# A change to a kernel

A Trainium2 kernel in raw Bass. Each change is traced through the code before it is run; then its result is given, and at the end why.

## The kernel

This version passes the check below. Parts that the changes do not touch are left out, as marked.

~~~python
from contextlib import ExitStack
import numpy as np
import concourse.bass as bass
from concourse import mybir
F32 = mybir.dt.float32
F32R = mybir.dt.float32r
F16 = mybir.dt.float16
BF16 = mybir.dt.bfloat16
I32 = mybir.dt.int32
ALU = mybir.AluOpType
ACT = mybir.ActivationFunctionType
AX = mybir.AxisListType
P = 128
TG = 4
GN = TG * P
# ... lines 16 to 19 left out
SLOT = 256
SLOTS = 39
LAMBDA_INIT = 0.8 - 0.6
class Names:
# ... lines 24 to 30 left out
    def sem(self, name):
        sem = self.nc.alloc_semaphore(f"{self.prefix}_{name}")
        self.sems.append(sem)
        return sem
    def sb(self, name, shape, dt):
        return self.ctx.enter_context(self.nc.sbuf_tensor(f"{self.prefix}_{name}", shape, dt))
    def ps(self, name, shape, dt):
        return self.ctx.enter_context(self.nc.psum_tensor(f"{self.prefix}_{name}", shape, dt))
# ... lines 39 to 45 left out
        self.engine, self.sem, self.per_round = engine, sem, per_round
# ... lines 47 to 58 left out
class ExpertWeights:
    def __init__(self, nc, ctx, w):
        self.w = w
        D, E = w["router_T"].shape
        NE, H = E + 1, w["w1"].shape[2]
        NC = H // P
        nm = Names(nc, ctx, "exp")
        self.up_hi = nm.sb("up_hi", [P, NE, 2, H], F16)
        self.up_lo = nm.sb("up_lo", [P, NE, 2, H], F16)
        self.down_hi = nm.sb("down_hi", [P, NE, NC, P], F16)
        self.down_lo = nm.sb("down_lo", [P, NE, NC, P], F16)
# ... lines 70 to 73 left out
        self.earlier = nm.sb("earlier", [P, P], F16)
        self.ones = nm.sb("ones", [P, P], F16)
# ... lines 76 to 80 left out
        self.xs = nc.dram_tensor("exp_xs", [rows, 2 * P], F16, kind="Internal").ap()
        self.ys = nc.dram_tensor("exp_ys", [SLOTS * SLOT, P], F32, kind="Internal").ap()
def sorted_moe(nc, tag, x, neghalf, made, ew, first_layer, x_loaded=None, later=None):
    w = ew.w
    E = ew.router_hi.shape[1]
    NE = E + 1
    H = ew.up_hi.shape[3]
    NC = H // P
    NT = x.shape[1] - TG
    NG = NT // TG
# ... lines 91 to 99 stand in the diff
        if first_layer:
            up = nm.sb("up", [P, NE, 2, H], F32)
            down = nm.sb("down", [P, NE, NC, P], F32)
            router = nm.sb("router", [P, E], F32)
            ident = nm.sb("ident", [P, P], F32)
            before = nm.sb("before", [P, P], F32)
        stats = nm.sb("stats", [P, NT, 6], F32)
        mv = nm.sb("mv", [P, NT, 2], F32)
        var = nm.sb("var", [P, NT], F32)
        rstd = nm.sb("rstd", [P, NT], F32)
        shift = nm.sb("shift", [P, NT], F32)
        xn = nm.sb("xn", [P, 2, TG, P], F32)
# ... lines 112 to 120 left out
        either = nm.sb("either", [P, NB, TB + 1, E], F16)
        base = nm.sb("base", [P, TB, E], F32)
# ... lines 123 to 127 left out
        run = nm.sb("run", [P, E], F32)
# ... lines 129 to 149 left out
        expert_tab = nm.sb("expert_tab", [P, SLOTS], I32)
# ... lines 151 to 156 left out
        y_sb = nm.sb("y_sb", [P, YR, J, P], F32)
        yg = nm.sb("yg", [P, 2, TG, 2, P], F32)
        t_ps = nm.ps("t_ps", [P, 2, 2 * GN], F16)
# ... lines 160 to 167 stand in the diff
        up_hi_done = nm.sem("up_hi_done")
        up_split = nm.sem("up_split")
        down_hi_done = nm.sem("down_hi_done")
        down_split = nm.sem("down_split")
# ... lines 172 to 176 left out
        shift_ready = nm.sem("shift_ready")
        xn_ready = nm.sem("xn_ready")
        xn_hi = nm.sem("xn_hi")
        xn_lo = nm.sem("xn_lo")
        xT_in_psum = nm.sem("xT_in_psum")
        xT_ready = nm.sem("xT_ready")
# ... lines 183 to 185 left out
        rows_ready = nm.sem("rows_ready")
# ... lines 187 to 204 left out
        y_ready = nm.sem("y_ready")
# ... lines 206 to 215 left out
        s_done = nm.sem("s_done")
        s_added = nm.sem("s_added")
        block = ctx.enter_context(nc.Block())
        @block.sync
        def _(sp):
# ... lines 221 to 240 left out
            def fetch_rows(s):
                row = sp.value_load(row_tab[0:1, s:s + 1], min_val=0, max_val=E * REGION + P * PAD - SLOT)
                if s >= XR:
                    sp.wait_ge(gT_in_psum, s - XR + 1)
                sp.dma_start(xg[:, s % XR], ew.xs[bass.ds(row, SLOT)].rearrange("(j p) d -> p j d", p=P)).then_inc(row_in[s % XR], 16)
            def store_rows(s):
                sp.wait_ge(y_ready, s + 1)
                sp.dma_start(ew.ys[s * SLOT:(s + 1) * SLOT].rearrange("(j p) d -> p j d", p=P), y_sb[:, s % YR]).then_inc(y_stored[s % YR], 16)
            sp.wait_ge(scattered, (2 * NT + 2) * 16)
# ... lines 250 to 260 stand in the diff
                pool.wait_ge(var_ready, g + 1)
                nc.gpsimd.tensor_tensor(rstd[:, g * TG:(g + 1) * TG], var[:, g * TG:(g + 1) * TG], neghalf[:, 0:TG],
                                        ALU.pow).then_inc(rstd_ready, 1)
            def scatter(b):
                pool.wait_ge(rows_ready, b + 1)
# ... lines 266 to 302 left out
        def _(a):
# ... lines 304 to 306 left out
            def normalise(g):
                a.wait_ge(shift_ready, g + 1)
                if g >= 2:
                    a.wait_ge(xn_lo, g - 1)
                for t in range(TG):
                    n = g * TG + t
                    last = nc.scalar.activation(xn[:, g % 2, t], x[:, n], ACT.Identity, bias=shift[:, n:n + 1], scale=rstd[:, n:n + 1])
                last.then_inc(xn_ready, 1)
                a.wait_ge(xn_ready, g + 1)
                nc.scalar.activation(xh[:, g * TG:(g + 1) * TG, 0], xn[:, g % 2], ACT.Copy).then_inc(xn_hi, 1)
            def keep_xT(g):
                a.wait_ge(xT_in_psum, g + 1)
                nc.scalar.activation(xT[:, g].rearrange("p a n -> p (a n)"), t_ps[:, g % 2], ACT.Copy).then_inc(xT_ready, 1)
            def gate_tanh(b):
                a.wait_ge(gap_ready, b + 1)
                nc.scalar.activation(tgap[:, b * TB:(b + 1) * TB], gap[:, b * TB:(b + 1) * TB], ACT.Tanh, scale=0.5).then_inc(tgap_ready, 1)
            def shared_act(g):
                for c in range(NC):
                    n = g * NC + c
# ... lines 326 to 333 stand in the diff
                    a.wait_ge(s_h, n + 1)
                    if n >= HR:
                        a.wait_ge(s_done, (n - HR) // NC + 1)
                    nc.scalar.activation(h_hi[:, n % HR], h[:, c], ACT.Copy).then_inc(s_hi, 1)
            order = [E] + list(range(E)) if first_layer else []
            for g in range(NG + 1):
                if g < NG:
# ... lines 341 to 346 stand in the diff
                    gate_tanh((g - 4) // 2)
# ... lines 348 to 357 stand in the diff
                    if s >= 2:
                        a.wait_ge(h_ready, s - 1)
                    nc.scalar.activation(act[:, s % 2], g_ps[:, s % 2], ACT.Silu).then_inc(act_ready, 1)
                if s >= 3:
                    n = s - 3
                    a.wait_ge(y_in_psum, n + 1)
                    if n >= YR:
                        a.wait_ge(y_stored[n % YR], 16 * (n // YR))
                    nc.scalar.activation(y_sb[:, n % YR].rearrange("p j d -> p (j d)"), o_ps[:, n % 2, 0:J * P], ACT.Copy).then_inc(y_ready, 1)
                if s < SLOTS:
                    a.wait_ge(h_ready, s + 1)
# ... lines 369 to 376 stand in the diff
            step.begin(0)
            def statistics(g):
                for t in range(g * TG, (g + 1) * TG):
                    last = nc.vector.bn_stats(stats[:, t], x[:, t])
                step(last, made)
                for t in range(g * TG, (g + 1) * TG):
                    last = nc.vector.bn_aggr(mv[:, t], stats[:, t])
                step(last)
                nc.vector.tensor_scalar(var[:, g * TG:(g + 1) * TG], mv[:, g * TG:(g + 1) * TG, 1], LN_EPS, None,
                                        ALU.add).then_inc(var_ready, 1)
            def shift_of(g):
                dve.wait_ge(rstd_ready, g + 1)
                tiles = slice(g * TG, (g + 1) * TG)
                nc.vector.scalar_tensor_tensor(shift[:, tiles], mv[:, tiles, 0], -1.0, rstd[:, tiles], ALU.mult,
                                               ALU.mult).then_inc(shift_ready, 1)
# ... lines 392 to 395 left out
            def first_of_equals(k, values, tiles):
                flat = "p t e -> p (t e)"
# ... lines 398 to 402 left out
            def route(b):
# ... lines 404 to 409 left out
                nc.vector.tensor_tensor(either[:, b, 0:TB], chosen[:, 0, tiles], chosen[:, 1, tiles], ALU.add).then_inc(either_ready, 1)
# ... lines 411 to 419 stand in the diff
                step(nc.vector.tensor_tensor(ends[:], run[:], ew.pad_of[:, 0:E], ALU.mult))
                step(nc.vector.tensor_reduce(end[:], ends[:], op=ALU.add, axis=AX.X))
                place, spare = ew.pad_of[:, E:E + 1], ew.pad_of[:, E + 1:E + 2]
                nc.vector.tensor_tensor(one_row[:], end[:], place, ALU.add)
                step(nc.vector.tensor_scalar(end_up[:], end[:], float(PAD - 1), None, ALU.add))
                step(nc.vector.tensor_scalar(end_up[:], end_up[:], PAD.bit_length() - 1, None, ALU.logical_shift_right))
                nc.vector.tensor_tensor(pad_rows[:, 0:1], end_up[:], place, ALU.add)
                nc.vector.tensor_tensor(to_spare[:], spare, one_row[:], ALU.subtract)
                step(nc.vector.tensor_scalar(covered[:], end_up[:], float(PAD), None, ALU.mult))
                step(nc.vector.tensor_tensor(covered[:], one_row[:], covered[:], ALU.is_ge))
                step(nc.vector.tensor_tensor(to_spare[:], to_spare[:], covered[:], ALU.mult))
                nc.vector.tensor_tensor(pad_rows[:, 1:2], one_row[:], to_spare[:], ALU.add).then_inc(pads_ready, 1)
            def make_tables():
# ... lines 433 to 455 left out
            def gates():
                dve.wait_ge(tgap_ready, NB)
                nc.vector.tensor_scalar(gate[:, 0], tgap[:], 0.25, 0.25, ALU.mult, ALU.add)
                step(nc.vector.tensor_scalar(gate[:, 1], tgap[:], -0.25, 0.25, ALU.mult, ALU.add))
# ... lines 460 to 465 stand in the diff
                    dve.wait_ge(s_act, n + 1)
                    dve.wait_ge(s_u, n + 1)
                    if n >= 2:
                        dve.wait_ge(s_lo, n - 1)
                    nc.vector.tensor_tensor(h[:, c], act[:, c], u_ps[:, c], ALU.mult).then_inc(s_h, 1)
            def shared_low(g):
                for c in range(NC):
                    n = g * NC + c
                    dve.wait_ge(s_hi, n + 1)
                    if n >= HR:
                        dve.wait_ge(s_done, (n - HR) // NC + 1)
                    nc.vector.tensor_tensor(h_lo[:, n % HR], h[:, c], h_hi[:, n % HR], ALU.subtract).then_inc(s_lo, 1)
# ... lines 478 to 484 stand in the diff
                    dve.wait_ge(u_ready, s - 1)
                nc.vector.tensor_copy(xgT[:, s % 2].rearrange("p a n -> p (a n)"), t_ps[:, s % 2, 0:2 * SLOT]).then_inc(gT_ready, 1)
# ... lines 487 to 494 left out
            if first_layer:
# ... lines 496 to 501 left out
                nc.vector.tensor_tensor(ew.router_lo[:], router[:], ew.router_hi[:], ALU.subtract).then_inc(router_split, 1)
            nc.vector.tensor_copy(run[:], ew.region[:])
            shift_of(0)
            order = [E] + list(range(E)) if first_layer else []
            for g in range(NG + 4):
                if g + AHEAD < NG:
                    statistics(g + AHEAD)
                if g >= 3 and g % 2 and (g - 3) // 2 < NB:
                    route((g - 3) // 2)
                if g < NG:
                    low(g)
                    if g + 1 < NG:
                        shift_of(g + 1)
                if g >= 3 and g % 2 and (g - 3) // 2 < NB:
# ... lines 516 to 536 stand in the diff
                    keep_gT(s + 1)
                dve.wait_ge(act_ready, s + 1)
                dve.wait_ge(u_ready, s + 1)
                if s >= 2:
# ... lines 541 to 556 stand in the diff
                    for t in range(TG):
                        n = k * TG + t
                        last = nc.vector.scalar_tensor_tensor(x[:, n], yg[:, k % 2, t, i], gate[:, i, n:n + 1], x[:, n], ALU.mult, ALU.add)
                        last.then_inc(x_added, 1)
# ... lines 561 to 567 stand in the diff
                pe.wait_ge(xn_lo, g + 1)
                if g >= 2:
                    pe.wait_ge(xT_ready, g - 1)
# ... lines 571 to 574 left out
                last.then_inc(xT_in_psum, 1)
            def router_product(g):
                pe.wait_ge(xT_ready, g + 1)
                for t in range(TG):
                    cols = slice(t * P, (t + 1) * P)
                    out = r_ps[:, g // 2, (g % 2) * TG + t]
                    parts = [(0, ew.router_hi), (0, ew.router_lo), (1, ew.router_hi)]
                    for i, (part, r) in enumerate(parts):
                        last = nc.tensor.matmul(out, xT[:, g, part, cols], r[:], start=(i == 0), stop=(i == 2))
                last.then_inc(logits_in_psum, 1)
# ... lines 585 to 594 stand in the diff
                for c in range(NC):
                    n = g * NC + c
                    for which, ps, done in ((0, g_ps, s_g), (1, u_ps, s_u)):
                        if n >= 2:
                            pe.wait_ge(s_act if which == 0 else s_h, n - 1)
                        cols = slice(c * P, (c + 1) * P)
                        for i, (wt, part) in enumerate(((ew.up_hi, 0), (ew.up_hi, 1), (ew.up_lo, 0))):
                            last = nc.tensor.matmul(ps[:, c], wt[:, E, which, cols], xT[:, g, part], start=(i == 0), stop=(i == 2))
# ... lines 603 to 617 stand in the diff
            def transpose_rows(s):
                pe.wait_ge(row_in[s % XR], 16 * (s // XR + 1))
                if s >= 2:
                    pe.wait_ge(gT_ready, s - 1)
                for part in range(2):
                    for j in range(J):
                        c0 = part * SLOT + j * P
# ... lines 625 to 632 stand in the diff
                        pe.wait_ge(act_ready if which == 0 else h_ready, s - 1)
                    for c in range(NC):
                        for i, (wt, part) in enumerate(((ew.up_hi, 0), (ew.up_hi, 1), (ew.up_lo, 0))):
                            lhs = wt[:, bass.ds(e, 1), which, c * P:(c + 1) * P].rearrange("p a b -> p (a b)")
# ... lines 637 to 642 stand in the diff
                if s >= 2:
                    pe.wait_ge(y_ready, s - 1)
                for j in range(J):
                    n = 0
                    for c in range(NC):
                        cols = slice(c * SLOT + j * P, c * SLOT + (j + 1) * P)
# ... lines 649 to 654 left out
            pe.wait_ge(router_split, 1) if first_layer else None
            for g in range(NG + 4):
                if g < NG:
                    transpose_x(g)
                if 1 <= g <= NG:
# ... lines 660 to 677 stand in the diff
                    transpose_rows(s + 1)
                expert_up(s)
                if s >= 2:
                    expert_down(s - 2)
# ... lines 682 to 692 stand in the diff
        F = w["fc1_q"].shape[1]
        NF, (D, CS) = w["wv_f"].shape[0], w["cs_w1T"].shape
        nm = Names(nc, ctx, "later")
# ... lines 696 to 699 left out
        self.cols = nm.sb("cols", [P, 2 + F // P], F32)
# ... lines 701 to 707 left out
        D, QKV = w["wqkv"].shape
# ... lines 709 to 746 left out
def dequantized_weights(nc, ctx, later):
    F = later.q1.shape[1]
    NC = F // P
    nm = Names(nc, ctx, "deq")
    q1, q2, s1, s2, cols, bias2 = later.q1, later.q2, later.s1, later.s2, later.cols, later.bias2
# ... lines 752 to 775 left out
def quantized_ffn(nc, tag, x, ident, neghalf, made, w, out_tiles=None, stored=None):
    NC = w["hi1"].shape[1] // P
    NG = x.shape[1] // TG - 1
    with ExitStack() as ctx:
        nm = Names(nc, ctx, tag)
        stats = nm.sb("stats", [P, TG, 6], F32)
        mv = nm.sb("mv", [P, 2, TG, 2], F32)
# ... lines 783 to 788 left out
        shift = nm.sb("shift", [P, 2, TG], F32)
# ... lines 790 to 798 left out
        t_ps = nm.ps("t_ps", [P, GN], F32)
# ... lines 800 to 812 left out
        y_ready = nm.sem("y_ready")
# ... lines 814 to 894 left out
            def statistics(g, b):
                stats_step.begin(g)
                for t in range(TG):
                    last = nc.vector.bn_stats(stats[:, t], x[:, g * TG + t])
                stats_step(last, made)
                for t in range(TG):
                    last = nc.vector.bn_aggr(mv[:, b, t], stats[:, t])
                stats_step(last)
                stats_step.end()
                nc.vector.tensor_scalar(var[:], mv[:, b, :, 1], LN_EPS, None, ALU.add).then_inc(var_ready, 1)
# ... lines 905 to 914 left out
            def normalise(g, b):
                dve.wait_ge(r1_ready, g + 1)
                nc.vector.tensor_tensor(r01[:, b], r0[:, b], r1[:, b], ALU.mult).then_inc(r01_ready, 1)
                dve.wait_ge(r01_ready, g + 1)
                for t in range(TG):
                    last = nc.vector.tensor_scalar(hn[:, t], x[:, g * TG + t], mv[:, b, t, 0:1], r01[:, b, t:t + 1],
                                                   ALU.subtract, ALU.mult)
                last.then_inc(hn_ready, 1)
# ... lines 923 to 929 left out
                nc.vector.tensor_scalar(hT[:], t_ps[:], w["cols"][:, 0:1], w["cols"][:, 1:2],
                                        ALU.mult, ALU.add).then_inc(hT_copied, 1)
# ... lines 932 to 1008 left out
def diff_attention(nc, tag, x, ident, neghalf, made, later):
    HEADS, HD = 16, 8
    MAPS = 2 * HEADS
    CH = MAPS // 4
    S = 2 * P
    NB = (x.shape[1] - TG) // 2
# ... lines 1015 to 1017 left out
    RING = 6
# ... lines 1019 to 1025 left out
        nm = Names(nc, ctx, tag)
# ... lines 1027 to 1038 left out
        mv = nm.sb("mv", [P, 2, 2], F32)
        var = nm.sb("var", [P, 2], F32)
        rstd = nm.sb("rstd", [P, 2], F32)
        xn = nm.sb("xn", [P, 2, P], F32)
        xT_hi = nm.sb("xT_hi", [P, S], F32R)
        xT_lo = nm.sb("xT_lo", [P, S], F32R)
# ... lines 1045 to 1052 left out
        qT = nm.sb("qT", [P, 2, CH, S], F16)
        qmT = nm.sb("qmT", [P, 2, CH, S], F16)
        kT = nm.sb("kT", [P, CH, S], F16)
# ... lines 1056 to 1072 left out
        prepared = nm.sem("prepared")
# ... lines 1074 to 1080 left out
        xn_ready = nm.sem("xn_ready")
        xT_in_psum = nm.sem("xT_in_psum")
        xT_hi_ready = nm.sem("xT_hi_ready")
        xT_ready = nm.sem("xT_ready")
# ... lines 1085 to 1102 left out
        v_ready = nm.sem("v_ready")
# ... lines 1104 to 1280 left out
            def statistics(b):
                a_step.begin(b)
                for j in range(2):
                    last = nc.vector.bn_stats(stats[:, j], x[:, b * 2 + j])
                a_step(last, made)
                for j in range(2):
                    last = nc.vector.bn_aggr(mv[:, j], stats[:, j])
                a_step(last)
                a_step.end()
                nc.vector.tensor_scalar(var[:], mv[:, :, 1], LN_EPS, None, ALU.add).then_inc(var_ready, 1)
# ... lines 1291 to 1574 left out
def linear_attention(nc, tag, x, ident, neghalf, made, later):
    NF = later.lin_wo.shape[1]
    CS = later.lin_c.shape[1]
# ... lines 1578 to 1584 stand in the diff
        w_in, c_in, wo, cs2, b1, rows = later.lin_w, later.lin_c, later.lin_wo, later.lin_cs2, later.lin_b1, later.lin_rows
        w_hi = nm.sb("w_hi", [P, 2 + NF, P], F32R)
        w_lo = nm.sb("w_lo", [P, 2 + NF, P], F32R)
# ... lines 1588 to 1591 left out
        lam_scale = nm.sb("lam_scale", [P, 1], F32)
        lam_shift = nm.sb("lam_shift", [P, 1], F32)
        stats = nm.sb("stats", [P, TG, 6], F32)
# ... lines 1595 to 1624 stand in the diff
        xT_ready = nm.sem("xT_ready")
        hid_in_psum = nm.sem("hid_in_psum")
# ... lines 1627 to 1632 stand in the diff
        v_ready = nm.sem("v_ready")
        state_ready = nm.sem("state_ready")
        y_ready = nm.sem("y_ready")
# ... lines 1636 to 1646 left out
        def early(g, n):
            return isinstance(g, int) and g < n
        @block.gpsimd
        def _(pool):
# ... lines 1651 to 1699 stand in the diff
            once = Steps(dve, once_own, 0)
            once.begin(0)
            stats_step = Steps(dve, stats_own, 2)
            def statistics(g, b):
                stats_step.begin(g)
                for t in range(TG):
                    last = nc.vector.bn_stats(stats[:, t], x[:, g * TG + t])
                stats_step(last, made)
                for t in range(TG):
                    last = nc.vector.bn_aggr(mv[:, b, t], stats[:, t])
# ... lines 1710 to 1732 stand in the diff
            once(nc.vector.tensor_copy(c_hi[:], c_in[:]))
            once(nc.vector.tensor_tensor(c_lo[:], c_in[:], c_hi[:].bitcast(F32), ALU.subtract))
            dve.wait_ge(base_ready, 1)
            once(nc.vector.tensor_scalar(tbase[:], tbase[:], 0.5, 0.5, ALU.mult, ALU.add))
            once(nc.vector.tensor_scalar(lam_scale[:], tbase[:], 0.1, None, ALU.mult))
# ... lines 1738 to 1783 stand in the diff
            pairs(dve, group)
            add_out(NG - 1, 1)
            dve.wait_ge(x_added, NG)
        @block.tensor
# ... lines 1788 to 1795 stand in the diff
                    last = nc.tensor.matmul(out, wt, xt[:, b], start=(i == 0), stop=(i == 2))
                return last
            def hidden(g, b):
                pe.wait_ge(xT_ready, g + 1)
                if not early(g, 1):
# ... lines 1801 to 1815 stand in the diff
                if f == 0 and not early(g, 2):
# ... lines 1817 to 1822 left out
            pe.wait_ge(prepared, 1)
# ... lines 1824 to 1827 left out
            def group(g, b, is_first, prepares):
# ... lines 1829 to 1842 stand in the diff
                    elif not is_first:
                        output(g - 1, 1 - b, NF - LAG + f)
# ... lines 1845 to 1847 left out
def build(nc, phases, x_d, const, ins, out_d):
    T = x_d.shape[0] * x_d.shape[1] // P
    with ExitStack() as ctx:
        nm = Names(nc, ctx, "all")
        x = nm.sb("x", [P, T + TG, P], F32)
        ident = nm.sb("ident", [P, P], F32)
# ... lines 1854 to 1860 left out
        experts = ExpertWeights(nc, ctx, ins)
# ... lines 1862 to 1904 left out
    E = d["router_T"].shape[1]
# ... lines 1906 to 1939 left out
def program(nc, arrays, phases="abcdef"):
    ins = {k: nc.dram_tensor(f"in_{k}", v.shape, mybir.dt.from_np(v.dtype), kind="ExternalInput").ap()
# ... lines 1942 to 1952 left out
~~~

## The check

Each version is built for the chip and then run in the instruction-level simulator with its race detector on. The run must end, and the outputs must be finite and agree with the reference within bounds. A version can fail by a data race, a semaphore race, a deadlock, NaN or inf, wrong values, a read of memory that it has not written, or a refusal by the build. The simulator fills memory that was never written with NaN and refuses most reads of bytes that still belong to an earlier tile.

## Change 1, to the kernel above

~~~diff
--- before.py
+++ after.py
@@ -91,9 +91,9 @@
     TB = 2 * TG
     NB = NT // TB
     J = SLOT // P
-    XR, HR, YR = 4, 4, 4
+    XR, HR, YR = 8, 4, 4
+    HELD = 6
     AHEAD = 3
-    EARLY = 2
     LAST = -3.0e38
     with ExitStack() as ctx:
         nm = Names(nc, ctx, tag)
@@ -160,8 +160,8 @@
         g_ps = nm.ps("g_ps", [P, 2, 512], F32)
         u_ps = nm.ps("u_ps", [P, 2, 512], F32)
         o_ps = nm.ps("o_ps", [P, 2, 512], F32)
-        r_ps = o_ps[:, 0, 0:NT * E].rearrange("p (b t e) -> p b t e", b=NB, e=E)
-        c_ps = o_ps[:, 1, 0:NB * (TB + 1) * E].rearrange("p (b t e) -> p b t e", b=NB, e=E)
+        r_ps = o_ps[:, 1, 0:NT * E].rearrange("p (b t e) -> p b t e", b=NB, e=E)
+        c_ps = o_ps[:, 1, NT * E:NT * E + 2 * (TB + 1) * E].rearrange("p (b t e) -> p b t e", b=2, e=E)
         up_in = [nm.sem(f"up_in{e}") for e in range(NE)]
         down_in = nm.sem("down_in")
         consts_in = nm.sem("consts_in")
@@ -250,11 +250,11 @@
             if first_layer:
                 sp.wait_ge(spare_in, 16)
             sp.wait_ge(tables_ready, 1)
-            for s in range(SLOTS + XR):
+            for s in range(SLOTS + HELD):
                 if s < SLOTS:
                     fetch_rows(s)
-                if s >= XR:
-                    store_rows(s - XR)
+                if s >= HELD:
+                    store_rows(s - HELD)
         @block.gpsimd
         def _(pool):
             def rstd_of(g):
@@ -326,8 +326,6 @@
                     a.wait_ge(s_g, n + 1)
                     if n >= 2:
                         a.wait_ge(s_h, n - 1)
-                    elif g == 0:
-                        pass
                     nc.scalar.activation(act[:, c], g_ps[:, c], ACT.Silu).then_inc(s_act, 1)
                 for c in range(NC):
                     n = g * NC + c
@@ -341,6 +339,8 @@
                     normalise(g)
                 if g >= 1:
                     keep_xT(g - 1)
+                if g >= 2:
+                    shared_act(g - 2)
                 if order:
                     split_high(order.pop(0))
                 if g >= 4 and g % 2 == 0:
@@ -348,10 +348,8 @@
             gate_tanh(NB - 1)
             for e in order:
                 split_high(e)
-            for g in range(EARLY):
-                shared_act(g)
-            if EARLY:
-                a.wait_ge(s_done, EARLY)
+            shared_act(NG - 1)
+            a.wait_ge(s_done, NG)
             for s in range(SLOTS + 3):
                 if s < SLOTS:
                     a.wait_ge(g_ready, s + 1)
@@ -369,8 +367,6 @@
                     if s >= HR:
                         a.wait_ge(y_in_psum, s - HR + 1)
                     nc.scalar.activation(h_hi[:, s % HR], h[:, s % 2], ACT.Copy).then_inc(hi_ready, 1)
-            for g in range(EARLY, NG):
-                shared_act(g)
         @block.vector
         def _(dve):
             step = Steps(dve, dve_own, 0)
@@ -411,9 +407,9 @@
                 nc.vector.tensor_tensor(gap[:, tiles], top[:, 0], top[:, 1], ALU.subtract).then_inc(gap_ready, 1)
             def place_rows(b):
                 dve.wait_ge(ranks_in_psum, b + 1)
-                step(nc.vector.tensor_tensor(base[:], c_ps[:, b, 0:TB], run[:].unsqueeze(1).broadcast_to([P, TB, E]), ALU.add))
+                step(nc.vector.tensor_tensor(base[:], c_ps[:, b % 2, 0:TB], run[:].unsqueeze(1).broadcast_to([P, TB, E]), ALU.add))
                 nc.vector.tensor_tensor(placed[:], chosen[:, :, b * TB:(b + 1) * TB], base[:].unsqueeze(1).broadcast_to([P, 2, TB, E]), ALU.mult)
-                step(nc.vector.tensor_tensor(run[:], run[:], c_ps[:, b, TB], ALU.add))
+                step(nc.vector.tensor_tensor(run[:], run[:], c_ps[:, b % 2, TB], ALU.add))
                 with nc.allow_low_precision(reason="whole numbers below 2**24"):
                     nc.vector.tensor_reduce(rows[:, :, b * TB:(b + 1) * TB], placed[:], op=ALU.add, axis=AX.X).then_inc(rows_ready, 1)
             def make_pads():
@@ -460,6 +456,10 @@
             def split_low(e, n):
                 dve.wait_ge(up_hi_done, n + 1)
                 nc.vector.tensor_tensor(ew.up_lo[:, e], up[:, e], ew.up_hi[:, e], ALU.subtract).then_inc(up_split, 1)
+            def split_down(part):
+                dve.wait_ge(down_in, 32)
+                step(nc.vector.tensor_copy(ew.down_hi[:, part], down[:, part]))
+                nc.vector.tensor_tensor(ew.down_lo[:, part], down[:, part], ew.down_hi[:, part], ALU.subtract).then_inc(down_split, 1)
             def shared_h(g):
                 for c in range(NC):
                     n = g * NC + c
@@ -478,7 +478,7 @@
             def shared_add(g):
                 dve.wait_ge(s_done, g + 1)
                 xs = x[:, g * TG:(g + 1) * TG].rearrange("p t d -> p (t d)")
-                nc.vector.scalar_tensor_tensor(xs, o_ps[:, g % 2], 0.5, xs, ALU.mult, ALU.add).then_inc(s_added, 1)
+                nc.vector.scalar_tensor_tensor(xs, o_ps[:, 0], 0.5, xs, ALU.mult, ALU.add).then_inc(s_added, 1)
             def keep_gT(s):
                 dve.wait_ge(gT_in_psum, s + 1)
                 if s >= 2:
@@ -516,21 +516,22 @@
                     place_rows((g - 3) // 2)
                 if first_layer and 0 <= g - 1 < NE:
                     split_low(order[g - 1], g - 1)
-            make_pads()
-            make_tables()
+                if first_layer and g == 1:
+                    split_down(slice(E, NE))
+                if 0 <= g - 2 < NG:
+                    shared_h(g - 2)
+                    if g >= 4:
+                        shared_add(g - 4)
+                    shared_low(g - 2)
+                if g == NG + 2:
+                    make_pads()
+                    make_tables()
+            shared_add(NG - 2)
+            shared_add(NG - 1)
             if first_layer:
-                dve.wait_ge(down_in, 32)
-                for part in (slice(E, NE), slice(0, E)):
-                    step(nc.vector.tensor_copy(ew.down_hi[:, part], down[:, part]))
-                    nc.vector.tensor_tensor(ew.down_lo[:, part], down[:, part], ew.down_hi[:, part], ALU.subtract).then_inc(down_split, 1)
+                split_down(slice(0, E))
             gates()
             make_y_rows()
-            for g in range(EARLY):
-                shared_h(g)
-                shared_low(g)
-                shared_add(g)
-            if EARLY:
-                dve.wait_ge(s_done, EARLY)
             keep_gT(0)
             for s in range(SLOTS):
                 if s + 1 < SLOTS:
@@ -541,16 +542,9 @@
                     dve.wait_ge(lo_ready, s - 1)
                 nc.vector.tensor_tensor(h[:, s % 2], act[:, s % 2], u_ps[:, s % 2], ALU.mult).then_inc(h_ready, 1)
             n_added = 0
+            dve.wait_ge(s_added, NG)
             for k in range(NG):
-                if k + EARLY < NG:
-                    shared_h(k + EARLY)
-                    shared_low(k + EARLY)
-                    if k:
-                        shared_add(k + EARLY - 1)
-                elif k + EARLY == NG:
-                    shared_add(NG - 1)
                 dve.wait_ge(fetched[k % 2], 16 * 2 * TG * (k // 2 + 1))
-                dve.wait_ge(s_added, min(k + EARLY, NG) if k else EARLY)
                 for i in range(2):
                     if i:
                         dve.wait_ge(x_added, n_added)
@@ -561,7 +555,6 @@
                         n_added += 1
                 dve.wait_ge(x_added, n_added)
                 nc.vector.engine_nop().then_inc(fetch_used, 1)
-            dve.wait_ge(s_added, NG)
         @block.tensor
         def _(pe):
             def transpose_x(g):
@@ -585,10 +578,12 @@
             def ranks(b):
                 pe.wait_ge(either_ready, b + 1)
                 flat = "p t e -> p (t e)"
-                nc.tensor.matmul(c_ps[:, b].rearrange(flat), ew.earlier[:], either[:, b].rearrange(flat),
+                if b >= 2:
+                    pe.wait_ge(rows_ready, b - 1)
+                nc.tensor.matmul(c_ps[:, b % 2].rearrange(flat), ew.earlier[:], either[:, b].rearrange(flat),
                                  start=True, stop=False, skip_group_check=True)
                 for d in range(1, TB + 1):
-                    last = nc.tensor.matmul(c_ps[:, b, d:].rearrange(flat), ew.ones[:], either[:, b, 0:TB + 1 - d].rearrange(flat),
+                    last = nc.tensor.matmul(c_ps[:, b % 2, d:].rearrange(flat), ew.ones[:], either[:, b, 0:TB + 1 - d].rearrange(flat),
                                             start=False, stop=(d == TB), skip_group_check=True)
                 last.then_inc(ranks_in_psum, 1)
             def shared_up(g):
@@ -603,15 +598,15 @@
                         last.then_inc(done, 1)
             def shared_down(g):
                 pe.wait_ge(s_lo, (g + 1) * NC)
-                if g >= 2:
-                    pe.wait_ge(s_added, g - 1)
+                if g >= 1:
+                    pe.wait_ge(s_added, g)
                 for t in range(TG):
                     n = 0
                     cols = slice(t * P, (t + 1) * P)
                     for c in range(NC):
                         k = (g * NC + c) % HR
                         for hp, wp in ((h_hi, ew.down_hi), (h_hi, ew.down_lo), (h_lo, ew.down_hi)):
-                            last = nc.tensor.matmul(o_ps[:, g % 2, cols], hp[:, k, cols], wp[:, E, c],
+                            last = nc.tensor.matmul(o_ps[:, 0, cols], hp[:, k, cols], wp[:, E, c],
                                                     start=(n == 0), stop=(n == 3 * NC - 1))
                             n += 1
                 last.then_inc(s_done, 1)
@@ -625,8 +620,10 @@
                         last = nc.tensor.transpose(t_ps[:, s % 2, c0:c0 + P], xg[:, s % XR, j, part * P:(part + 1) * P], ew.ident_h[:])
                 last.then_inc(gT_in_psum, 1)
             experts = {}
+            def expert_of(s):
+                experts[s] = pe.value_load(expert_tab[0:1, s:s + 1], min_val=0, max_val=E)
             def expert_up(s):
-                e = experts[s] = pe.value_load(expert_tab[0:1, s:s + 1], min_val=0, max_val=E)
+                e = experts[s]
                 pe.wait_ge(gT_ready, s + 1)
                 for which, ps, done in ((0, g_ps, g_ready), (1, u_ps, u_ready)):
                     if s >= 2:
@@ -637,6 +634,8 @@
                             last = nc.tensor.matmul(ps[:, s % 2, c * SLOT:(c + 1) * SLOT], lhs, xgT[:, s % 2, part],
                                                     start=(i == 0), stop=(i == 2))
                     last.then_inc(done, 1)
+                    if which == 0 and s + 1 < SLOTS:
+                        expert_of(s + 1)
             def expert_down(s):
                 e = experts.pop(s)
                 pe.wait_ge(lo_ready, s + 1)
@@ -660,18 +659,20 @@
                     router_product(g - 1)
                 if g >= 3 and g % 2 and (g - 3) // 2 < NB:
                     ranks((g - 3) // 2)
+                if 1 <= g <= NG:
+                    if first_layer and g == 1:
+                        pe.wait_ge(up_split, 1)
+                    shared_up(g - 1)
+                if 2 <= g <= NG + 1:
+                    if first_layer and g == 2:
+                        pe.wait_ge(down_split, 1)
+                    shared_down(g - 2)
             if first_layer:
                 pe.wait_ge(up_split, NE)
+                pe.wait_ge(down_split, 2)
             pe.wait_ge(tables_ready, 1)
-            if first_layer:
-                pe.wait_ge(down_split, 2)
-            for g in range(EARLY):
-                shared_up(g)
-                if g:
-                    shared_down(g - 1)
-            if EARLY:
-                shared_down(EARLY - 1)
-                pe.wait_ge(s_added, EARLY)
+            pe.wait_ge(s_added, NG)
+            expert_of(0)
             transpose_rows(0)
             for s in range(SLOTS):
                 if s + 1 < SLOTS:
@@ -682,11 +683,6 @@
             expert_down(SLOTS - 2)
             expert_down(SLOTS - 1)
             pe.wait_ge(y_ready, SLOTS)
-            for g in range(EARLY, NG):
-                shared_up(g)
-                if g > EARLY:
-                    shared_down(g - 1)
-            shared_down(NG - 1)
 class LaterWeights:
     def __init__(self, nc, ctx, w):
         self.w = w
@@ -1578,7 +1574,9 @@
     NG = x.shape[1] // TG - 1
     S = 2 * P
     RING = 4
+    STATES = 4
     LAG = 3
+    HALF_F = NF // 2
     DECAY_MAX = 0.9995
     with ExitStack() as ctx:
         nm = Names(nc, ctx, tag)
@@ -1595,30 +1593,33 @@
         mv = nm.sb("mv", [P, 2, TG, 2], F32)
         var = nm.sb("var", [P, TG], F32)
         rstd = nm.sb("rstd", [P, 2, TG], F32)
+        shift = nm.sb("shift", [P, 2, TG], F32)
         xn = nm.sb("xn", [P, TG, P], F32)
         xT_hi = nm.sb("xT_hi", [P, 2, GN], F32R)
         xT_lo = nm.sb("xT_lo", [P, 2, GN], F32R)
         hid = nm.sb("hid", [CS, GN], F32)
         th = nm.sb("th", [P, GN], F32)
-        lam = nm.sb("lam", [P, 2, GN], F32)
         kT = nm.sb("kT", [P, 2, GN], F32)
         qT = nm.sb("qT", [P, 2, GN], F32)
-        kv = nm.sb("kv", [P, 2, GN], F32)
-        state = nm.sb("state", [P, 2, GN], F32)
+        v_sb = nm.sb("v_sb", [P, 2, GN], F32)
+        kv = nm.sb("kv", [P, RING, GN], F32)
+        state = nm.sb("state", [P, STATES, GN], F32)
         y = nm.sb("y", [P, RING, GN], F32)
-        t_ps = nm.ps("t_ps", [P, GN], F32)
+        tkq_ps = nm.ps("tkq_ps", [P, GN], F32)
         c_ps = nm.ps("c_ps", [P, GN], F32)
-        kq_ps = nm.ps("kq_ps", [P, GN], F32)
+        lam_ps = nm.ps("lam_ps", [P, 2, GN], F32)
         v_ps = nm.ps("v_ps", [P, 2, GN], F32)
         o_ps = nm.ps("o_ps", [P, 2, GN], F32)
         base_ready = nm.sem("base_ready")
         prepared = nm.sem("prepared")
         once_own = nm.sem("once_own")
         stats_own = nm.sem("stats_own")
-        lam_own = nm.sem("lam_own")
-        kv_own = nm.sem("kv_own")
+        kv_dve = nm.sem("kv_dve")
+        kv_pool = nm.sem("kv_pool")
+        v_copied = nm.sem("v_copied")
         var_ready = nm.sem("var_ready")
         rstd_ready = nm.sem("rstd_ready")
+        shift_ready = nm.sem("shift_ready")
         xn_ready = nm.sem("xn_ready")
         xT_in_psum = nm.sem("xT_in_psum")
         xT_hi_ready = nm.sem("xT_hi_ready")
@@ -1627,6 +1628,7 @@
         hid_ready = nm.sem("hid_ready")
         lc_in_psum = nm.sem("lc_in_psum")
         th_ready = nm.sem("th_ready")
+        lam_raw = nm.sem("lam_raw")
         lam_ready = nm.sem("lam_ready")
         kq_in_psum = nm.sem("kq_in_psum")
         kq_ready = nm.sem("kq_ready")
@@ -1651,49 +1653,84 @@
             def scale_of(g, b):
                 pool.wait_ge(var_ready, g + 1)
                 nc.gpsimd.tensor_tensor(rstd[:, b], var[:], neghalf[:, 0:TG], ALU.pow).then_inc(rstd_ready, 1)
+            def outer(g, b, f):
+                pool.wait_ge(v_copied, g * HALF_F + f // 2 + 1)
+                if not early(g, 1) or f >= RING:
+                    pool.wait_ge(state_ready, g * NF + f + 1 - RING)
+                nc.gpsimd.tensor_tensor(kv[:, f % RING], v_sb[:, (f // 2) % 2], kT[:, b], ALU.mult).then_inc(kv_pool, 1)
             scale_of(0, 0)
             scale_of(1, 1)
             def group(g, b, is_first, prepares):
                 for f in range(NF):
                     n = g * NF + f
+                    if f % 2 == 0:
+                        outer(g, b, f + 1)
                     pool.wait_ge(state_ready, n + 1)
                     if not (is_first and f < RING):
                         pool.wait_ge(y_used, n + 1 - RING)
-                    nc.gpsimd.tensor_tensor(y[:, f % RING], state[:, f % 2], qT[:, b], ALU.mult).then_inc(y_ready, 1)
-                    if f == 2 and prepares:
+                    nc.gpsimd.tensor_tensor(y[:, f % RING], state[:, f % STATES], qT[:, b], ALU.mult).then_inc(y_ready, 1)
+                    if f == 4 and prepares:
                         scale_of(g + 2, b)
             pairs(pool, group)
         @block.scalar
         def _(a):
             a.wait_ge(later.lin_in, later.LIN_LOADS)
             nc.scalar.activation(tbase[:], rows[:, 1:2], ACT.Tanh, scale=0.5).then_inc(base_ready, 1)
-            a.wait_ge(prepared, 1)
+            def normalise(g, b):
+                a.wait_ge(shift_ready, g + 1)
+                if not early(g, 1):
+                    a.wait_ge(xT_in_psum, g)
+                for t in range(TG):
+                    last = nc.scalar.activation(xn[:, t], x[:, g * TG + t], ACT.Identity, bias=shift[:, b, t:t + 1],
+                                                scale=rstd[:, b, t:t + 1])
+                last.then_inc(xn_ready, 1)
             def high(g, b):
                 a.wait_ge(xT_in_psum, g + 1)
-                nc.scalar.activation(xT_hi[:, b], t_ps[:], ACT.Copy).then_inc(xT_hi_ready, 1)
+                nc.scalar.activation(xT_hi[:, b], tkq_ps[:], ACT.Copy).then_inc(xT_hi_ready, 1)
             def hidden(g):
                 a.wait_ge(hid_in_psum, g + 1)
                 nc.scalar.activation(hid[:], c_ps[0:CS], ACT.Tanh, bias=b1[:, 0:1]).then_inc(hid_ready, 1)
-            def decay(g):
+            def decay(g, b):
                 a.wait_ge(lc_in_psum, g + 1)
                 nc.scalar.activation(th[:], c_ps[:], ACT.Tanh, bias=half_b2[:, 0:1], scale=0.5).then_inc(th_ready, 1)
+                a.wait_ge(th_ready, g + 1)
+                if not early(g, 2):
+                    a.wait_ge(state_ready, (g - 1) * NF)
+                inside = lam_ps[:, b].rearrange("p (s t) -> p s t", t=S)[:, :, 1:]
+                nc.scalar.activation(inside, th[:].rearrange("p (s t) -> p s t", t=S)[:, :, 1:], ACT.Identity,
+                                     bias=lam_shift[:, 0:1], scale=lam_scale[:, 0:1]).then_inc(lam_raw, 1)
             def copy_kq(g, b, which):
                 a.wait_ge(kq_in_psum, g * 2 + which + 1)
-                nc.scalar.activation((kT, qT)[which][:, b], kq_ps[:], ACT.Copy).then_inc(kq_ready, 1)
+                nc.scalar.activation((kT, qT)[which][:, b], tkq_ps[:], ACT.Copy).then_inc(kq_ready, 1)
+            def copy_v(g, f):
+                a.wait_ge(v_ready, g * NF + f + 1)
+                if not early(g, 1) or f >= 4:
+                    a.wait_ge(kv_pool, g * HALF_F + f // 2 - 1)
+                nc.scalar.activation(v_sb[:, (f // 2) % 2], v_ps[:, 1], ACT.Copy).then_inc(v_copied, 1)
+            normalise(0, 0)
+            a.wait_ge(prepared, 1)
             high(0, 0)
             hidden(0)
             copy_kq(0, 0, 0)
-            decay(0)
+            decay(0, 0)
             copy_kq(0, 0, 1)
             def group(g, b, is_first, prepares):
                 if prepares:
+                    normalise(g + 1, 1 - b)
+                copy_v(g, 1)
+                if prepares:
                     high(g + 1, 1 - b)
+                copy_v(g, 3)
+                if prepares:
                     hidden(g + 1)
                     if not early(g, 1):
                         a.wait_ge(y_ready, g * NF)
                     copy_kq(g + 1, 1 - b, 0)
-                    decay(g + 1)
+                copy_v(g, 5)
+                if prepares:
+                    decay(g + 1, 1 - b)
                     copy_kq(g + 1, 1 - b, 1)
+                copy_v(g, 7)
             pairs(a, group)
         @block.vector
         def _(dve):
@@ -1710,23 +1747,19 @@
                 stats_step(last)
                 stats_step.end()
                 nc.vector.tensor_scalar(var[:], mv[:, b, :, 1], LN_EPS, None, ALU.add).then_inc(var_ready, 1)
-            def normalise(g, b):
+            def shift_of(g, b):
                 dve.wait_ge(rstd_ready, g + 1)
-                for t in range(TG):
-                    last = nc.vector.tensor_scalar(xn[:, t], x[:, g * TG + t], mv[:, b, t, 0:1], rstd[:, b, t:t + 1],
-                                                   ALU.subtract, ALU.mult)
-                last.then_inc(xn_ready, 1)
+                nc.vector.scalar_tensor_tensor(shift[:, b], mv[:, b, :, 0], -1.0, rstd[:, b], ALU.mult, ALU.mult).then_inc(shift_ready, 1)
             def low(g, b):
                 dve.wait_ge(xT_hi_ready, g + 1)
-                nc.vector.tensor_tensor(xT_lo[:, b], t_ps[:], xT_hi[:, b].bitcast(F32), ALU.subtract).then_inc(xT_ready, 1)
-            def make_lam(g, b):
-                dve.wait_ge(th_ready, g + 1)
-                nc.vector.tensor_scalar(lam[:, b], th[:], lam_scale[:, 0:1], lam_shift[:, 0:1], ALU.mult, ALU.add).then_inc(lam_own, 1)
-                dve.wait_ge(lam_own, g + 1)
-                nc.vector.tensor_scalar(lam[:, b], lam[:, b], 0.0, DECAY_MAX, ALU.max, ALU.min).then_inc(lam_ready, 1)
+                nc.vector.tensor_tensor(xT_lo[:, b], tkq_ps[:], xT_hi[:, b].bitcast(F32), ALU.subtract).then_inc(xT_ready, 1)
+            def bound_lam(g, b):
+                dve.wait_ge(lam_raw, g + 1)
+                nc.vector.tensor_scalar(lam_ps[:, b], lam_ps[:, b], 0.0, DECAY_MAX, ALU.max, ALU.min).then_inc(lam_ready, 1)
             statistics(0, 0)
-            normalise(0, 0)
+            shift_of(0, 0)
             statistics(1, 1)
+            nc.vector.memset(lam_ps[:].rearrange("p b (s t) -> p (b s) t", t=S)[:, :, 0], 0.0)
             dve.wait_ge(later.lin_in, later.LIN_LOADS)
             once(nc.vector.tensor_copy(w_hi[:], w_in[:]))
             once(nc.vector.tensor_tensor(w_lo[:], w_in[:], w_hi[:].bitcast(F32), ALU.subtract))
@@ -1738,46 +1771,45 @@
             once(nc.vector.tensor_scalar(lam_shift[:], tbase[:], 1.1, None, ALU.mult))
             nc.vector.tensor_scalar(half_b2[:], rows[:, 0:1], 0.5, None, ALU.mult).then_inc(prepared, 1)
             low(0, 0)
-            make_lam(0, 0)
+            shift_of(1, 1)
+            bound_lam(0, 0)
             def outer(g, b, f):
-                n = g * NF + f
                 if f == 0:
                     dve.wait_ge(kq_ready, g * 2 + 1)
-                dve.wait_ge(v_ready, n + 1)
-                if not (early(g, 1) and f < 2):
-                    dve.wait_ge(state_ready, n - 1)
-                nc.vector.tensor_tensor(kv[:, f % 2], v_ps[:, f % 2], kT[:, b], ALU.mult).then_inc(kv_own, 1)
+                dve.wait_ge(v_ready, g * NF + f + 1)
+                nc.vector.tensor_tensor(kv[:, f % RING], v_ps[:, 0], kT[:, b], ALU.mult).then_inc(kv_dve, 1)
             def scan(g, b, f):
                 n = g * NF + f
                 if f == 0:
                     dve.wait_ge(lam_ready, g + 1)
                     dve.wait_ge(kq_ready, g * 2 + 2)
-                dve.wait_ge(kv_own, n + 1)
-                if not (early(g, 1) and f < 2):
-                    dve.wait_ge(y_ready, n - 1)
-                for s in range(GN // S):
-                    cols = slice(s * S, (s + 1) * S)
-                    last = nc.vector.tensor_tensor_scan(state[:, f % 2, cols], lam[:, b, cols], kv[:, f % 2, cols],
-                                                        0.0, ALU.mult, ALU.add)
-                last.then_inc(state_ready, 1)
+                if f % 2:
+                    dve.wait_ge(kv_pool, g * HALF_F + f // 2 + 1)
+                else:
+                    dve.wait_ge(kv_dve, g * HALF_F + f // 2 + 1)
+                if not early(g, 1) or f >= STATES:
+                    dve.wait_ge(y_ready, n + 1 - STATES)
+                nc.vector.tensor_tensor_scan(state[:, f % STATES], lam_ps[:, b], kv[:, f % RING],
+                                             0.0, ALU.mult, ALU.add).then_inc(state_ready, 1)
             def add_out(g, b):
                 dve.wait_ge(y_used, (g + 1) * NF)
                 xs = x[:, bass.ds(g * TG, TG)].rearrange("p t d -> p (t d)")
                 nc.vector.tensor_tensor(xs, xs, o_ps[:, b], ALU.add).then_inc(x_added, 1)
             def group(g, b, is_first, prepares):
                 for f in range(NF):
-                    outer(g, b, f)
+                    if f % 2 == 0:
+                        outer(g, b, f)
                     if f >= 1:
                         scan(g, b, f - 1)
                     if prepares:
-                        if f == 0:
-                            normalise(g + 1, 1 - b)
-                        if f == 3:
-                            statistics(g + 2, b)
                         if f == 2:
                             low(g + 1, 1 - b)
+                        if f == 4:
+                            statistics(g + 2, b)
+                        if f == 6:
+                            shift_of(g + 2, b)
                         if f == 7:
-                            make_lam(g + 1, 1 - b)
+                            bound_lam(g + 1, 1 - b)
                     if f == 5 and not is_first:
                         add_out(g - 1, 1 - b)
                 scan(g, b, NF - 1)
@@ -1788,8 +1820,10 @@
         def _(pe):
             def transpose_x(g):
                 pe.wait_ge(xn_ready, g + 1)
+                if not early(g, 1):
+                    pe.wait_ge(kq_ready, g * 2)
                 for t in range(TG):
-                    last = nc.tensor.transpose(t_ps[:, t * P:(t + 1) * P], xn[:, t], ident[:])
+                    last = nc.tensor.transpose(tkq_ps[:, t * P:(t + 1) * P], xn[:, t], ident[:])
                 last.then_inc(xT_in_psum, 1)
             def three(out, hi, lo, b):
                 for i, (wt, xt) in enumerate(((hi, xT_hi), (hi, xT_lo), (lo, xT_hi))):
@@ -1801,15 +1835,15 @@
                     pe.wait_ge(th_ready, g)
                 three(c_ps[0:CS], c_hi[:], c_lo[:], b).then_inc(hid_in_psum, 1)
             def project(g, b, which):
-                if not (early(g, 1) and which == 0):
-                    pe.wait_ge(kq_ready, g * 2 + which)
-                three(kq_ps[:], w_hi[:, which], w_lo[:, which], b).then_inc(kq_in_psum, 1)
+                if which == 1:
+                    pe.wait_ge(kq_ready, g * 2 + 1)
+                three(tkq_ps[:], w_hi[:, which], w_lo[:, which], b).then_inc(kq_in_psum, 1)
             def decay(g):
                 pe.wait_ge(hid_ready, g + 1)
                 nc.tensor.matmul(c_ps[:], cs2[:], hid[:], start=True, stop=True).then_inc(lc_in_psum, 1)
             def project_v(g, b, f):
-                if not (early(g, 1) and f < 2):
-                    pe.wait_ge(kv_own, g * NF + f - 1)
+                if not early(g, 1) or f >= 2:
+                    pe.wait_ge(v_copied if f % 2 else kv_dve, g * HALF_F + f // 2)
                 three(v_ps[:, f % 2], w_hi[:, 2 + f], w_lo[:, 2 + f], b).then_inc(v_ready, 1)
             def output(g, b, f):
                 pe.wait_ge(y_ready, g * NF + f + 1)
@@ -1829,14 +1863,13 @@
                 for f in range(NF):
                     project_v(g, b, f)
                     if prepares:
-                        if f == 2:
+                        if f == 1:
                             transpose_x(g + 1)
-                        if f == 5:
+                        if f == 3:
                             hidden(g + 1, 1 - b)
                             project(g + 1, 1 - b, 0)
-                        if f == min(7, 5 + 1):
+                        if f == 5:
                             decay(g + 1)
-                        if f == min(7, 5 + 2):
                             project(g + 1, 1 - b, 1)
                     if f >= LAG:
                         output(g, b, f - LAG)
~~~

### Trace

1. The diff, hunk by hunk.
 - `sorted_moe` constants: XR becomes 8, `HELD = 6` is new, and EARLY goes.
 - PSUM views: `r_ps` moves to `o_ps` bank 1. `c_ps` becomes two rotating blocks behind it in the same bank.
 - SP: stores trail fetches by HELD.
 - ACT: `shared_act(g - 2)` enters the normalising loop, with a tail call and a wait on `s_done` NG. The old early and late calls go.
 - DVE: `c_ps[:, b % 2]` in `place_rows`; `split_down`; shared_h, shared_add and shared_low enter the loop; `shared_add` reads `o_ps[:, 0]`; the final loop loses its shared work.
 - PE: `ranks` gains a wait on `rows_ready`. `shared_up(g - 1)` and `shared_down(g - 2)` enter the loop, writing `o_ps[:, 0]` with a wait on `s_added`. The expert id loads one slot ahead.
 - `linear_attention`: rings for kv, state and v_sb; `lam_ps` in PSUM; `tkq_ps` shared by transpose and k/q; odd products on Pool; normalisation on ACT.

2. SP ring. `fetch_rows(8)` reuses slot 0 and waits `gT_in_psum` >= 1. Store 2 is issued after fetch 8. Fetch 13 needs `gT_in_psum` >= 6, and SP has by then issued stores 0 to 6. `transpose_rows(5)` is reached after `expert_down(2)`, which waits `y_ready` >= 1. Copying y for slots 0 to 3 needs no store, so this fetch closes. At s = 44 the last store is 38. All 39 stores are issued.

3. Width of bank 1. `g_ps` is [P, 2, 512], is indexed by c in the shared path and holds NC*SLOT columns in the expert path, so NC = 2. NT and E are not printed. NT = 32 and E = 8 would match 39 slots (64 row blocks of 128 make 32 slots, plus 7). `r_ps` then takes 256 columns and `c_ps` 2*9*8 = 144, giving 400 of 512. The shape fits under that inference.

4. Do two accumulation groups collide in bank 1? The Trainium skill, "PSUM — Partial Sum Buffer", says that a start clears written bits over the whole bank in the touched quadrants. `router_product` finishes each three-matmul group before PE issues `ranks`, and `ranks` finishes its nine matmuls before the next router group. The groups are not interleaved, and finished data is kept. Closed.

5. Can PE write bank 1 while DVE reads it in `place_rows(b)`? Take b = 0. DVE reads at iteration 3, and the next router write is `router_product(3)` at PE iteration 4. Before it, PE iteration 3 runs `shared_down(1)`, which executes `pe.wait_ge(s_lo, (g + 1) * NC)`, value 4. That value comes from `shared_low(1)` at DVE iteration 3, placed after `place_rows(0)`. The strict DVE queue puts the read first, so this pair is ordered. It also shows that PE and DVE are now tied together once per trip.

6. The tie in the other direction. Can DVE always reach the add for which `shared_down` waits? The facts:
 - PE, iteration g, in order: transpose_x(g), router_product(g-1), ranks((g-3)//2) when g is odd and at least 3, shared_up(g-1), shared_down(g-2).
 - `shared_down(k)` has `if g >= 1: pe.wait_ge(s_added, g)`, so it needs `s_added` >= k, which is `shared_add(k-1)`.
 - DVE, iteration g, in order: statistics, route((g-3)//2) when odd, low(g), shift_of(g+1), place_rows((g-3)//2) when odd, the splits, shared_h(g-2), shared_add(g-4) for g >= 4, shared_low(g-2).
 - `shared_add(k-1)` therefore runs at DVE iteration k+3, while its consumer `shared_down(k)` sits at PE iteration k+2.

7. First trips.
 - PE iteration 2: `shared_down(0)` waits `s_lo` >= 2 from DVE iteration 2 and has no `s_added` wait. It completes and `s_done` = 1.
 - PE iteration 3: ranks(0) and shared_up(2) are issued, then `shared_down(1)` waits `s_added` >= 1. DVE iteration 3 gets its ranks(0), passes place_rows(0), shared_h(1) and shared_low(1). DVE iteration 4 is even, so it has no ranks wait. `shared_h(2)` needs `s_u` from shared_up(2), issued before `shared_down(1)`, and `s_act` from shared_act(2). `shared_add(0)` then has `s_done` = 1 and raises `s_added` to 1. PE is released.

8. The next trip. PE iteration 4 issues transpose_x(4), router_product(3) and shared_up(3), then `shared_down(2)` stops on `s_added` >= 2. The only increment of `s_added` is the one in `shared_add`, and value 2 needs `shared_add(1)`, which is called when g - 4 = 1, at DVE iteration 5.
 DVE iteration 5 is odd, and it first calls `route(1)` and then `place_rows(1)`. `place_rows(1)` begins with `dve.wait_ge(ranks_in_psum, b + 1)`, value 2. Only `ranks(1)` gives that value, and PE calls it at g = 5, behind the blocked `shared_down(2)` of g = 4.
 The cycle is: PE shared_down(2) → shared_add(1) → place_rows(1) → ranks(1) → PE shared_down(2).

9. Could an unseen line break this cycle? The logits wait inside `route` is left out. It can only stop DVE earlier: even with the weakest wait, `place_rows(1)` stands before `shared_add(1)` in the printed loop. The other `shared_add` calls, for NG - 2 and NG - 1, follow the loop. Both queues are in program order, because semaphore waits hold the instruction stream; the LDWEIGHTS reordering on PE does not move a matmul across one. The cycle needs only NB >= 2 and NG >= 5, and the 39 slots imply far more.

10. Does something fail before that point? Bank 0 is written by `shared_down(0)` and read by `shared_add(0)` after `s_done`; `shared_down(1)` waits for the add. `h_hi` has four slots, and n = 4 waits `s_done` >= 1. `up_lo[:, E]` is ready by `up_split` >= 1 before shared_up(0), because `order` starts with E. `down_split` >= 1 covers part E before shared_down(0). No race shows in these trips.

11. Remaining places, briefly. PSUM in `linear_attention` is 1 + 1 + 2 + 2 + 2 = 8 banks, which fits. Pool touches only SBUF (`v_sb`, `kT`, `kv`), which is legal. `lam_ps` columns 0 and S are zeroed by the memset and never overwritten with nonzero values, so one scan over 512 columns resets at the sequence boundary. SBUF grows by 4 KiB in the MoE and about 8 KiB in linear attention; the totals cannot be formed.

12. Weighing. The cycle in step 8 is met in the first `sorted_moe` phase and on every schedule, since each edge is a fixed program order or a single-source wait. An SBUF refusal is only possible. The forecast is that PE stays on `s_added` >= 2 and DVE on a wait for PE's iteration 5, so the run never ends.

Verdict before the run: it deadlocks (chance of passing: 4 in 100).

### Result

The version deadlocked.

~~~text
DeadlockException: Deadlock detected!
simulate(): machine quiescent with 45 timeline(s) still parked — deadlock:
  core 0 I-131: parked on SemWait { wait: SyncWait { sync_type: semaphore, id: 136, ant_name: Some("moe0_scattered"), wait_mode: sem_ge_imm, wait_value: Some(1056), wait_reg: None }, receive_overhead_ns: 0 }
  core 0 I-1435: parked on SemWait { wait: SyncWait { sync_type: semaphore, id: 173, ant_name: Some("moe0_s_h"), wait_mode: sem_ge_imm, wait_value: Some(7), wait_reg: None }, receive_overhead_ns: 4 }
  core 0 I-2101: parked on SemWait { wait: SyncWait { sync_type: semaphore, id: 134, ant_name: Some("moe0_ranks_in_psum"), wait_mode: sem_ge_imm, wait_value: Some(2), wait_reg: None }, receive_overhead_ns: 7 }
  core 0 I-2917: parked on SemWait { wait: SyncWait { sync_type: semaphore, id: 177, ant_name: Some("moe0_s_added"), wait_mode: sem_ge_imm, wait_value: Some(2), wait_reg: None }, receive_overhead_ns: 29 }
[cut]
~~~

## Trying a fix

Step 8 found it: I-2917 is `shared_down(2)` parked on `moe0_s_added` 2, and I-2101 is `place_rows(1)` on `moe0_ranks_in_psum` 2. `shared_add(g - 4)` is one trip late; each add must run in the trip whose `shared_down` awaits it, keeping bank 0 guarded.

~~~diff
--- before.py
+++ after.py
@@ -521,11 +521,10 @@
                 if 0 <= g - 2 < NG:
                     shared_h(g - 2)
-                    if g >= 4:
-                        shared_add(g - 4)
+                    if g >= 3:
+                        shared_add(g - 3)
                     shared_low(g - 2)
                 if g == NG + 2:
                     make_pads()
                     make_tables()
-            shared_add(NG - 2)
             shared_add(NG - 1)
             if first_layer:
~~~

At DVE trip g, `shared_add(g - 3)` needs only `shared_down(g - 3)` of PE trip g - 1, and `ranks` of PE trip g precedes `shared_down(g - 2)`. The loop now adds groups 0 to NG - 2 and the tail adds NG - 1, so `s_added` still reaches NG. Buffers keep their sizes. The remaining risk is a fault hidden behind this deadlock, in the expert phase or in `linear_attention`; their printed waits appear to close. Chance of passing: 82 in 100.

The patched version passed the check.

The run confirms that the earlier `shared_add` opens the cycle and that nothing else printed fails the check; the patched version was not run on a chip. The fault is cured with the change kept. The add gives up one trip of slack after `shared_down`. The cause's "each add must run in the trip whose `shared_down` awaits it" is too strict: the head of the next DVE trip, before `route` and `place_rows`, would also break the cycle (not run).

## Why change 1 failed

The deciding rule comes from the code: each queue passes its waits in program order, so an awaited increment may not stand behind a wait on something the waiter issues later. Before the change every shared call followed the routing loop, so all ranks were already issued. A chip would hang too; the Trainium skill, "Debugging Trainium Hangs", lists unsatisfiable semaphore waits as a cause.

The trace in hindsight. The forecast was right, and step 8 decided it.

Step 2 is false where it says "`transpose_rows(5)` is reached after `expert_down(2)`". In the trip s = 4 the transpose is issued first, so it follows `expert_down(1)`, which has no `y_ready` wait; the fetch still closes.

Step 9 is false in "NB >= 2 and NG >= 5": with NG = 4 and NB = 2 the same calls stand at g = 4 and g = 5, so the cycle is already there.

Step 3 inferred NT, E and NC. The wait value 1056 of `moe0_scattered` is `(2 * NT + 2) * 16`, which settles NT = 32 and so NG = 8; E is still not printed. Steps 9 and 11 touched left-out lines, the wait in `route` and the SBUF totals. Both versions got past the build, so space was no obstacle, and the patched version passed, so the linear attention of step 11 showed no fault either.

To carry over. When work with its own semaphore handshake is moved into a loop that two engines already share, write both engines' order for each trip and check that no increment waited for stands behind a wait on something that the waiting engine issues only after its own wait, whether later in the same trip or in a later one.
